# A change to a kernel

A Trainium2 kernel in raw Bass. Each change is traced through the code before it is run; then its result is given, and at the end why.

## The inputs

From the reference program:

~~~python
kernel_name = 'mk_prb_d1_jaxref_r4_488456'
_drawn_inputs = setup_inputs
def setup_inputs(seed: int=0):
    np.random.seed(seed)
    _w = jnp.asarray
    def _L0_attn_setup():
        import jax, jax.numpy as jnp
        import numpy as np
        B, L, D = (4, 1024, 256)
        LN_EPS = 1e-05
        SCAN_EPS = 1e-08
        key = jax.random.key(seed)
        ks = jax.random.split(key, 5)
        s = 1.0 / np.sqrt(D)
        return {'X': jax.random.normal(ks[0], (B, L, D), dtype=jnp.float32), 'Wa': jax.random.normal(ks[1], (D, D), dtype=jnp.float32) * s, 'ba': jnp.zeros((D,), dtype=jnp.float32), 'Wb': jax.random.normal(ks[2], (D, D), dtype=jnp.float32) * s, 'bb': jnp.zeros((D,), dtype=jnp.float32), 'Wc': jax.random.normal(ks[3], (D, D), dtype=jnp.float32) * s, 'bc': jnp.zeros((D,), dtype=jnp.float32), 'gamma': jnp.ones((D,), dtype=jnp.float32), 'beta': jnp.zeros((D,), dtype=jnp.float32), 'h0': jax.random.normal(ks[4], (1, D), dtype=jnp.float32)}
    _L0_attn_in = _L0_attn_setup()
    def _L0_ffn_setup():
        import jax, jax.numpy as jnp
        import numpy as np
        EMB = 256
        FF = 4 * EMB
        def _ternary(w):
            scale = jnp.maximum(jnp.mean(jnp.abs(w)), 1e-08)
            w_t = jnp.clip(jnp.round(w / scale), -1.0, 1.0)
            return w + jax.lax.stop_gradient(w_t - w)
        key = jax.random.key(seed)
        kx, k1, k2, kb1, kb2 = jax.random.split(key, 5)
        x = jax.random.normal(kx, (4, 512, EMB), dtype=jnp.float32)
        lim1 = 1.0 / np.sqrt(EMB)
        lim2 = 1.0 / np.sqrt(FF)
        W1 = jax.random.uniform(k1, (FF, EMB), jnp.float32, -lim1, lim1)
        b1 = jax.random.uniform(kb1, (FF,), jnp.float32, -lim1, lim1)
        W2 = jax.random.uniform(k2, (EMB, FF), jnp.float32, -lim2, lim2)
        b2 = jax.random.uniform(kb2, (EMB,), jnp.float32, -lim2, lim2)
        return {'x': x, 'W1': W1, 'b1': b1, 'W2': W2, 'b2': b2}
    _L0_ffn_in = _L0_ffn_setup()
    _d = {'L0_attn_X': _L0_attn_in['X'], 'L0_attn_Wa': _L0_attn_in['Wa'], 'L0_attn_ba': _L0_attn_in['ba'], 'L0_attn_Wb': _L0_attn_in['Wb'], 'L0_attn_bb': _L0_attn_in['bb'], 'L0_attn_Wc': _L0_attn_in['Wc'], 'L0_attn_bc': _L0_attn_in['bc'], 'L0_attn_gamma': _L0_attn_in['gamma'], 'L0_attn_beta': _L0_attn_in['beta'], 'L0_attn_h0': _L0_attn_in['h0'], 'L0_ffn_W1': _L0_ffn_in['W1'], 'L0_ffn_b1': _L0_ffn_in['b1'], 'L0_ffn_W2': _L0_ffn_in['W2'], 'L0_ffn_b2': _L0_ffn_in['b2']}
    _x0 = _d['L0_attn_X']
    _d['L0_attn_X'] = jax.random.normal(jax.random.fold_in(jax.random.key(seed), 1), (4, 1024, 256), dtype=_x0.dtype)
    del _x0
    return _d
def setup_inputs(seed=0):
    import zlib
    import numpy as np
    out = dict(_drawn_inputs(seed))
    spreads = {'L0_attn_ba': (0.0, 0.8),
     'L0_attn_bb': (0.0, 2.0),
     'L0_attn_bc': (0.0, 2.0),
     'L0_attn_gamma': (1.0, 0.6),
     'L0_attn_beta': (0.0, 0.8)}
    factors = {'L0_attn_Wa': 8.0,
     'L0_attn_Wb': 8.0,
     'L0_attn_Wc': 8.0,
     'L0_attn_h0': 39.373,
     'L0_ffn_b1': 24.272,
     'L0_ffn_b2': 64.0}
    for name, (base, spread) in spreads.items():
        noise = np.random.default_rng([zlib.crc32(name.encode()), seed]).standard_normal(out[name].shape)
        drawn = base * np.exp(spread * noise) if base else spread * noise
        out[name] = jnp.asarray(drawn.astype(out[name].dtype))
    for name, factor in factors.items():
        out[name] = (out[name] * factor).astype(out[name].dtype)
    return out
~~~

## The kernel

This version passes the check below. Parts that the changes do not touch are left out, as marked.

~~~python
from contextlib import ExitStack
import concourse.bass as bass
from concourse import mybir
P = 128
ALU = mybir.AluOpType
ACT = mybir.ActivationFunctionType
AXIS = mybir.AxisListType
F32 = mybir.dt.float32
F16 = mybir.dt.float16
LN_EPS = 1e-5
SCAN_EPS = 1e-8
TERNARY_EPS = 1e-8
ROW_SCALE = 2.0**10
WEIGHT_SCALE = 2.0**6
PROJ_SCALE = ROW_SCALE * WEIGHT_SCALE
LOG_FLOOR = 2.0**-63
ROUNDER = 1.5 * 2.0**23
G_BUFFERS = 5
PIECES = 4
VECTOR_LOWS = (3, 6)
def build(nc, X, Wa, ba, Wb, bb, Wc, bc, gamma, beta, h0, W1, b1, W2, b2, out):
    TILES, L, D = X.shape
    FF = W1.shape[0]
    SUBS = L // P
    KB = D // P
    FB = FF // P
    HALF = L // 2
    HSUBS = SUBS // 2
    NPROJ = 3 * KB
    BN = 6
    PAIRS = SUBS // 2
    assert L == 1024 and KB == 2 and FB == 8 and D == 2 * P and FF == L and TILES >= 3
    PROJ_BIAS, STATE0, B2, B1 = 0, NPROJ, NPROJ + KB, NPROJ + 2 * KB
    NPAR = B1 + FB
    x_rows = X.rearrange("b (s p) d -> p b s d", p=P)
    out_rows = out.rearrange("b (s p) d -> p b s d", p=P)
    with ExitStack() as ctx:
        def sb(name, shape, dt=F32):
            return ctx.enter_context(nc.sbuf_tensor(name, shape, dt))
        def sem(name):
            return ctx.enter_context(nc.semaphore(name))
        slot = [ctx.enter_context(nc.psum_tensor(f"slot{i}", [P, L], F32)) for i in range(4)]
# ... lines 43 to 74 left out
        par = sb("par", [P, NPAR])
# ... lines 76 to 78 left out
        gamma_scaled = sb("gamma_scaled", [P, KB])
        beta_rows = sb("beta_rows", [P, D])
        beta_sums = sb("beta_sums", [P, NPROJ])
        abs_sums = sb("abs_sums", [P, 1 + KB])
# ... lines 83 to 89 left out
        def flat(t, a, b):
            return t[:, a:b, :].rearrange("p a b -> p (a b)")
# ... lines 92 to 97 left out
        w_beta = flat(state, 0, 2)[:, 0:NPROJ * D].rearrange("p (j d) -> p j d", d=D)
        piece_loaded = [sem(f"piece_loaded{i}") for i in range(PIECES)]
        x_loaded = [sem(f"x_loaded{i}") for i in range(TILES)]
        gamma_loaded = sem("gamma_loaded")
# ... lines 102 to 105 left out
        out_stored = sem("out_stored")
        pool_consts = sem("pool_consts")
        ident_started = sem("ident_started")
        ident_made = sem("ident_made")
        gamma_turned = sem("gamma_turned")
        gamma_ready = sem("gamma_ready")
        par_turned = sem("par_turned")
        par_ready = sem("par_ready")
        proj_turned = sem("proj_turned")
        proj_hi = sem("proj_hi")
        proj_lo = sem("proj_lo")
        par_scaled_made = sem("par_scaled_made")
        beta_loaded = sem("beta_loaded")
        beta_summed = sem("beta_summed")
        bias_ready = sem("bias_ready")
        abs_summed = sem("abs_summed")
        mean_abs = sem("mean_abs")
        mean_floored = sem("mean_floored")
        scale_ready = sem("scale_ready")
        w1_rounded = sem("w1_rounded")
        w1_ternary = sem("w1_ternary")
        w1_turned = [sem(f"w1_turned{h}") for h in range(2)]
        w2_rounded = sem("w2_rounded")
        w2_ternary = sem("w2_ternary")
        w2_turned = sem("w2_turned")
        bn_done = sem("bn_done")
        halves_done = sem("halves_done")
        moments_done = sem("moments_done")
        rsqrts_done = sem("rsqrts_done")
        shifts_done = sem("shifts_done")
        rsqrts_placed = sem("rsqrts_placed")
        zero_placed = sem("zero_placed")
        xn_done = sem("xn_done")
        zn_done = sem("zn_done")
        residual_done = sem("residual_done")
        z_turned = sem("z_turned")
        z_hi_first = sem("z_hi_first")
        z_lo_first = sem("z_lo_first")
        x_turned = sem("x_turned")
        x_hi_first = sem("x_hi_first")
        x_lo_first = sem("x_lo_first")
        z_hi_made = sem("z_hi_made")
        z_lo_made = sem("z_lo_made")
        x_hi_made = sem("x_hi_made")
        x_lo_made = sem("x_lo_made")
        z_hi_turned = sem("z_hi_turned")
        z_lo_turned = sem("z_lo_turned")
        x_hi_turned = sem("x_hi_turned")
        x_lo_turned = sem("x_lo_turned")
        first_gate_summed = sem("first_gate_summed")
        first_gate_done = sem("first_gate_done")
        gate_summed = sem("gate_summed")
        gate_done = sem("gate_done")
        decay_done = sem("decay_done")
        log_done = sem("log_done")
        keep_done = sem("keep_done")
        in_summed = sem("in_summed")
        read_summed = sem("read_summed")
        balance_done = sem("balance_done")
        term_done = sem("term_done")
        state_done = sem("state_done")
        read_done = sem("read_done")
        mixed_done = sem("mixed_done")
        up_summed = sem("up_summed")
        gelu_done = sem("gelu_done")
        g_hi_done = sem("g_hi_done")
        g_lo_done = sem("g_lo_done")
        vector_lo_done = sem("vector_lo_done")
        down_summed = sem("down_summed")
        out_done = sem("out_done")
        block = ctx.enter_context(nc.Block())
        def tile_rows(t, first, n):
            at = (t * SUBS + first) * D
            return rows[:, at:at + n * D]
        def last_block(t, s):
            return t == TILES - 1 and s == SUBS - 1
        def wait_low(engine, n):
            a, b = VECTOR_LOWS
            if n > a:
                engine.wait_ge(vector_lo_done, min(n, b) - a)
            engine.wait_ge(g_lo_done, n if n <= a else max(n - b, 0) + a)
        def block_sums(t, s):
            return slot[2][:, 0:D] if last_block(t, s) else pair_sums(s // 2)[:, s % 2 * D:(s % 2 + 1) * D]
        def first_gate(h, e):
            return slot[e][:, 0:HALF] if h == 0 else slot[2][:, e * HALF:(e + 1) * HALF]
        def zero_column(t):
            return slot[0 if t == 0 else 2][:, 0:1]
        in_slot, read_slot = slot[2], slot[3]
        x_turn_slot = (slot[3], slot[1])
        turned_first = [slot[0][:, k * D:(k + 1) * D] for k in range(KB)]
        turned_rest = [slot[k][:, HALF:L] for k in range(KB)]
        def pair_sums(i):
            return slot[i // 2][:, i % 2 * HALF:(i % 2 + 1) * HALF]
        @block.sync
        def _(sp):
            n = SUBS // PIECES
            for i in range(PIECES):
                sp.dma_start(tile_rows(0, i * n, n).rearrange("p (s d) -> p s d", d=D),
                             x_rows[:, 0, i * n:(i + 1) * n, :]).then_inc(piece_loaded[i], 16)
            sp.dma_start(w_proj[:, 0:KB, :], Wa.rearrange("(k p) d -> p k d", p=P)).then_inc(proj_loaded[0], 16)
            sp.wait_ge(piece_loaded[PIECES - 2], 16)
            sp.dma_start(beta_rows[:], beta.rearrange("(a d) -> a d", a=1).broadcast_to([P, D])).then_inc(beta_loaded, 16)
            for i, w in ((1, Wb), (2, Wc)):
                sp.dma_start(w_proj[:, i * KB:(i + 1) * KB, :],
                             w.rearrange("(k p) d -> p k d", p=P)).then_inc(proj_loaded[i], 16)
            sp.dma_start(w1_rows.rearrange("p (f d) -> p f d", d=D),
                         W1.rearrange("(f p) d -> p f d", p=P)).then_inc(w1_loaded, 16)
            for k in range(KB):
                sp.dma_start(w2_rows[:, k * FF:(k + 1) * FF], W2[k * P:(k + 1) * P, :]).then_inc(w2_loaded[k], 16)
            def load_x(t):
                sp.dma_start(tile_rows(t, 0, SUBS).rearrange("p (s d) -> p s d", d=D),
                             x_rows[:, t]).then_inc(x_loaded[t], 16)
            def turn_z(t):
                for src, dst, made, turned in ((z_hi_rows, z_hi[t % 2], z_hi_made, z_hi_turned),
                                               (z_lo_rows, z_lo[t % 2], z_lo_made, z_lo_turned)):
                    sp.wait_ge(made, t)
                    if t >= 2:
                        sp.wait_ge(read_summed, KB * (t - 1))
                    sp.dma_start_transpose(dst[:].rearrange("p s k q -> p (s k) q"), src[:]).then_inc(turned, 16)
            def turn_x_part(t, src, dst, made, turned):
                sp.wait_ge(up_summed, FB * t)
                sp.wait_ge(made, t)
                sp.dma_start_transpose(dst[:].rearrange("p s k q -> p (s k) q"), src[:]).then_inc(turned, 16)
            def turn_x_hi(t):
                turn_x_part(t, x_hi_rows, x_hi, x_hi_made, x_hi_turned)
            def turn_x_lo(t):
                turn_x_part(t, x_lo_rows, x_lo, x_lo_made, x_lo_turned)
            def store(t, s0, n, done):
                sp.wait_ge(out_done, done)
                sp.dma_start(out_rows[:, t, s0:s0 + n, :],
                             tile_rows(t, s0, n).rearrange("p (s d) -> p s d", d=D)).then_inc(out_stored, 16)
            sp.wait_ge(w1_loaded, 16)
            load_x(1)
            for h in range(2):
                sp.wait_ge(w1_ternary, h + 1)
                sp.dma_start_transpose(w1T[:, h * FB // 2:(h + 1) * FB // 2].rearrange("p f k q -> p (f k) q"),
                                       w1_tern[:, h * L:(h + 1) * L]).then_inc(w1_turned[h], 16)
            load_x(2)
            for k in range(KB):
                sp.wait_ge(w2_ternary, k + 1)
                sp.dma_start_transpose(w2T[:, :, k * P:(k + 1) * P], w2_tern[:, k * FF:(k + 1) * FF]
                                       ).then_inc(w2_turned, 16)
            load_x(3)
            turn_z(1)
            turn_x_hi(1)
            turn_x_lo(1)
            for t in range(TILES):
                for i in range(PAIRS):
                    if last_block(t, 2 * i + 1):
                        store(t, 2 * i, 1, PAIRS * TILES)
                        store(t, 2 * i + 1, 1, PAIRS * TILES + 1)
                    else:
                        store(t, 2 * i, 2, PAIRS * t + i + 1)
                if t + 2 < TILES:
                    turn_z(t + 2)
                    turn_x_hi(t + 2)
                    turn_x_lo(t + 2)
            sp.wait_ge(out_stored, 16 * (PAIRS * TILES + 1))
        @block.gpsimd
        def _(pool):
            nc.gpsimd.memset(ident[:], 0.0).then_inc(ident_started, 1)
            pool.wait_ge(ident_started, 1)
            nc.gpsimd.affine_select(out=ident[:], in_=ident[:], compare_op=ALU.not_equal, fill=1.0,
                                    base=0, pattern=[[-1, P]], channel_multiplier=1).then_inc(ident_made, 1)
            nc.gpsimd.memset(minus_half[:], -0.5).then_inc(pool_consts, 1)
            nc.gpsimd.memset(averager[:], 1.0 / (FF * D)).then_inc(pool_consts, 1)
            nc.gpsimd.memset(log_floor[:], LOG_FLOOR).then_inc(pool_consts, 1)
            def norm_rsqrts(t, c, done):
                pool.wait_ge(moments_done, done)
                nc.gpsimd.tensor_tensor(rsqrts[:, t, :, c], with_eps[:, t, :, c], minus_half[:, :, c],
                                        ALU.pow).then_inc(rsqrts_done, 1)
            def second_norm(t):
                pool.wait_ge(rsqrts_done, t + 2)
                pool.wait_ge(moments_done, 4 * t + 8)
                pool.wait_ge(z_hi_made, t - 1)
                pool.wait_ge(z_lo_made, t - 1)
                for s in range(SUBS):
                    nc.gpsimd.tensor_scalar(zn[:, s, :], tile_rows(t, s, 1), minus_mean[:, t, s:s + 1],
                                            rsqrts[:, t, 1, s:s + 1], ALU.add, ALU.mult).then_inc(zn_done, 1)
            def residuals(t):
                pool.wait_ge(rsqrts_done, t + 2)
                pool.wait_ge(moments_done, 4 * t + 8)
                nc.gpsimd.tensor_scalar(growth[:, t, :], rsqrts[:, t, 0, :], 1.0, 1.0, ALU.add, ALU.mult).then_inc(shifts_done, 1)
                nc.gpsimd.tensor_tensor(shift[:, t, :], minus_mean[:, t, :], rsqrts[:, t, 0, :],
                                        ALU.mult).then_inc(shifts_done, 1)
                pool.wait_ge(shifts_done, 2 * t + 2)
                pool.wait_ge(xn_done, SUBS * t + SUBS)
                pool.wait_ge(zn_done, SUBS * t + SUBS)
                for s in range(SUBS):
                    r = tile_rows(t, s, 1)
                    nc.gpsimd.tensor_scalar(r, r, growth[:, t, s:s + 1], shift[:, t, s:s + 1],
                                            ALU.mult, ALU.add).then_inc(residual_done, 1)
            def first_norm(t):
                pool.wait_ge(rsqrts_done, t + 2)
                pool.wait_ge(moments_done, 4 * t + 8)
                if t == 1:
                    pool.wait_ge(x_turned, 2)
                for s in range(SUBS):
                    nc.gpsimd.tensor_scalar(xn[:, s, :], tile_rows(t, s, 1), minus_mean[:, t, s:s + 1],
                                            rsqrts[:, t, 0, s:s + 1], ALU.add, ALU.mult).then_inc(xn_done, 1)
            def keep_of(e):
                pool.wait_ge(balance_done, e + 1)
                nc.gpsimd.tensor_scalar(keep[:, e, :], keep[:, e, :], 0.5, 0.5, ALU.mult, ALU.add).then_inc(keep_done, 1)
            def ternary(m, rows_of, tern, rounded, done):
                pool.wait_ge(scale_ready, m + 1)
                for h in range(2):
                    w = rows_of[:, h * L:(h + 1) * L]
                    nc.gpsimd.tensor_scalar(w, w, per_scale[:, m:m + 1], ROUNDER, ALU.mult, ALU.add).then_inc(rounded, 1)
                    pool.wait_ge(rounded, 2 * h + 1)
                    nc.gpsimd.tensor_scalar(w, w, ROUNDER + 1.0, ROUNDER - 1.0, ALU.min, ALU.max).then_inc(rounded, 1)
                    pool.wait_ge(rounded, 2 * h + 2)
                    nc.gpsimd.tensor_scalar(tern[:, h * L:(h + 1) * L], w, -ROUNDER, 1.0,
                                            ALU.add, ALU.mult).then_inc(done, 1)
            def low_gelu(t, f):
                pool.wait_ge(g_hi_done, FB * t + f + 1)
                if t >= 1 and f == 0:
                    pool.wait_ge(down_summed, PAIRS * t)
                if t == 0 and f < 2:
                    pool.wait_ge(w1_turned[f], 16)
                if t == 0 and f == 6:
                    pool.wait_ge(w2_turned, 16 * KB)
                nc.gpsimd.tensor_tensor(g_lo[:, f, :], gelu[:, f % G_BUFFERS, :], g_hi[:, f, :],
                                        ALU.subtract).then_inc(g_lo_done, 1)
# ... lines 329 to 354 left out
        def _(act):
# ... lines 356 to 362 left out
            def high_weights(src, j0, j1, n):
                act.wait_ge(proj_turned, n)
                for k in range(KB):
                    nc.scalar.activation(w_hi[:, k, j0 * P:j1 * P], src[k], ACT.Copy,
                                         scale=gamma_scaled[:, k:k + 1]).then_inc(proj_hi, 1)
            def high_first(h, turned, src, dst, done):
                act.wait_ge(turned, h + 1)
                nc.scalar.activation(dst[:, h * HSUBS:(h + 1) * HSUBS].rearrange("p s k q -> p (s k q)"), src[:], ACT.Copy,
                                     scale=ROW_SCALE).then_inc(done, 1)
            def magnitude_sums(i, w, out, loaded):
                act.wait_ge(loaded, 16)
                if i:
                    act.wait_ge(abs_summed, 1)
                nc.scalar.activation(out, w, ACT.Abs, accum_out=abs_sums[:, i:i + 1]).then_inc(abs_summed, 1)
            act.wait_ge(gamma_ready, 1)
            high_weights(turned_first, 0, KB, 1)
            high_first(0, z_turned, slot[2], z_hi[0], z_hi_first)
            high_weights(turned_rest, KB, NPROJ, 2)
            high_first(1, z_turned, slot[3], z_hi[0], z_hi_first)
            magnitude_sums(0, w1_rows, magnitudes, w1_loaded)
            def first_gates():
                act.wait_ge(bias_ready, 1)
                for h in range(2):
                    for e in range(KB):
                        act.wait_ge(first_gate_summed, KB * h + e + 1)
                        mm = nc.scalar.activation(gate[0][:, e, h * HALF:(h + 1) * HALF], first_gate(h, e), ACT.Sigmoid,
                                                  bias=bias_gate[:, e:e + 1], scale=1.0 / PROJ_SCALE)
                        mm.then_inc(gate_done if h == 1 else first_gate_done, 1)
            def gates(t):
                for e in range(KB):
                    act.wait_ge(gate_summed, KB * (t - 1) + e + 1)
                    if t == 1:
                        act.wait_ge(w2_ternary, 2)
                    if t >= 2:
                        act.wait_ge(state_done, KB * (t - 2) + e + 1)
                    nc.scalar.activation(gate[t % 2][:, e, :], slot[2 + e][:], ACT.Sigmoid, bias=bias_gate[:, e:e + 1],
                                         scale=1.0 / PROJ_SCALE).then_inc(gate_done, 1)
            def log(t, e):
                act.wait_ge(decay_done, KB * t + e + 1)
                nc.scalar.activation(keep[:, e, :], keep[:, e, :], ACT.Ln, bias=log_floor[:, 0:1],
                                     scale=1.0 / SCAN_EPS).then_inc(log_done, 1)
            def keeps(t):
                for e in range(KB):
                    act.wait_ge(log_done, KB * t + e + 1)
                    nc.scalar.activation(keep[:, e, :], keep[:, e, :], ACT.Sigmoid).then_inc(keep_done, 1)
            def balance(e):
                act.wait_ge(log_done, e + 1)
                nc.scalar.activation(keep[:, e, :], keep[:, e, :], ACT.Tanh, scale=0.5).then_inc(balance_done, 1)
            def high_z(t):
                act.wait_ge(zn_done, SUBS * t + SUBS)
                if t >= 2:
                    act.wait_ge(z_hi_turned, 16 * (t - 1))
                nc.scalar.activation(z_hi_rows[:], zn[:].rearrange("p s d -> p (s d)"), ACT.Copy,
                                     scale=ROW_SCALE).then_inc(z_hi_made, 1)
            def high_x(t):
                act.wait_ge(xn_done, SUBS * t + SUBS)
                if t >= 2:
                    act.wait_ge(x_hi_turned, 16 * (t - 1))
                    act.wait_ge(x_lo_made, t - 1)
                nc.scalar.activation(x_hi_rows[:], xn[:].rearrange("p s d -> p (s d)"), ACT.Copy,
                                     scale=ROW_SCALE).then_inc(x_hi_made, 1)
            def g_high(t, f):
                act.wait_ge(gelu_done, FB * t + f + 1)
                if t >= 1 and f == 0:
                    act.wait_ge(down_summed, PAIRS * t)
                nc.scalar.copy(g_hi[:, f, :], gelu[:, f % G_BUFFERS, :]).then_inc(g_hi_done, 1)
            def mixed(t, e):
                act.wait_ge(read_done, KB * t + e + 1)
                nc.scalar.activation(state[:, e, :], state[:, e, :], ACT.Identity, bias=par[:, B2 + e:B2 + e + 1],
                                     scale=1.0 / (PROJ_SCALE * PROJ_SCALE)).then_inc(mixed_done, 1)
            first_gates()
            high_first(0, x_turned, x_turn_slot[0], x_hi, x_hi_first)
            for k in range(KB):
                half = slice(k * FF, (k + 1) * FF)
                magnitude_sums(1 + k, w2_rows[:, half], magnitudes[:, half], w2_loaded[k])
            high_first(1, x_turned, x_turn_slot[1], x_hi, x_hi_first)
            for e in range(KB):
                log(0, e)
            for t in range(TILES):
                for f in range(FB):
                    act.wait_ge(up_summed, FB * t + f + 1)
                    n = FB * t + f - G_BUFFERS + 1
                    if n > 0:
                        wait_low(act, n)
                    nc.scalar.activation(gelu[:, f % G_BUFFERS, :], slot[f % 2][:], ACT.Gelu,
                                         bias=par[:, B1 + f:B1 + f + 1], scale=1.0 / ROW_SCALE).then_inc(gelu_done, 1)
                    if t == 0 and f < KB:
                        balance(f)
                    elif t == 0 and f < G_BUFFERS:
                        g_high(t, f - KB)
                        if f == G_BUFFERS - 1:
                            g_high(t, f - 1)
                    elif f >= 1:
                        g_high(t, f - 1)
                    if t + 1 < TILES and f == (5 if t == 0 else 1):
                        high_z(t + 1)
                    if 1 <= t < TILES - 1 and f == 3:
                        high_x(t + 1)
                    if t >= 1 and f == 4:
                        mixed(t, 0)
                g_high(t, FB - 1)
                if t == 0:
                    high_x(1)
                    mixed(0, 0)
                mixed(t, 1)
                if t + 1 < TILES:
                    gates(t + 1)
                    for e in range(KB):
                        log(t + 1, e)
                    keeps(t + 1)
        @block.tensor
        def _(pe):
            def half_subs(half):
                return slice(half * HSUBS, (half + 1) * HSUBS)
            def turn_weights(dst, i0, i1):
                n = (i1 - i0) * KB
                for i in range(i0, i1):
                    pe.wait_ge(proj_loaded[i], 16)
                for k in range(KB):
                    for j in range(n):
                        mm = nc.tensor.transpose(dst[k][:, j * P:(j + 1) * P],
                                                 w_proj[:, i0 * KB + j, k * P:(k + 1) * P], ident[:])
                mm.then_inc(proj_turned, 1)
            def turn_half(h, src, dst, turned):
                for s in range(HSUBS):
                    for k in range(KB):
                        mm = nc.tensor.transpose(dst[:, (s * KB + k) * P:(s * KB + k + 1) * P],
                                                 src[:, h * HSUBS + s, k * P:(k + 1) * P], ident[:])
                mm.then_inc(turned, 1)
            def average_magnitude(i0, i1, dst):
                pe.wait_ge(abs_summed, i1)
                for i in range(i0, i1):
                    mm = nc.tensor.matmul(dst, averager[:], abs_sums[:, i:i + 1], start=(i == i0), stop=(i == i1 - 1))
                mm.then_inc(mean_abs, 1)
            def project(t, dst, j):
                hi, lo = z_hi[t % 2], z_lo[t % 2]
                passes = [(w, z, k) for w, z in ((w_hi, hi), (w_lo, hi), (w_hi, lo)) for k in range(KB)]
                for n, (w, z, k) in enumerate(passes):
                    for half in range(2):
                        c = slice(half * HALF, (half + 1) * HALF)
                        mm = nc.tensor.matmul(dst[:, c], w[:, k, j * P:(j + 1) * P], z[:, half_subs(half), k, :],
                                              start=(n == 0), stop=(n == len(passes) - 1))
                return mm
            def project_gates_half(h):
                for e, low_z in ((0, False), (1, False), (0, True), (1, True)):
                    if low_z:
                        pe.wait_ge(z_lo_first, h + 1)
                        if h == 1 and e == 0:
                            average_magnitude(0, 1, slot[3][:, 0:1])
                    for n, (w, z) in enumerate(((w_hi, z_lo[0]),) if low_z else ((w_hi, z_hi[0]), (w_lo, z_hi[0]))):
                        for k in range(KB):
                            mm = nc.tensor.matmul(first_gate(h, e), w[:, k, e * P:(e + 1) * P], z[:, half_subs(h), k, :],
                                                  start=(not low_z and n == 0 and k == 0), stop=(low_z and k == KB - 1),
                                                  skip_group_check=True)
                    if low_z:
                        mm.then_inc(first_gate_summed, 1)
            def keep_warm(n):
                still = averager[:].bitcast(F16)
                for _ in range(n):
                    nc.tensor.matmul(slot[3][:, 0:D], still[:, 0:P], still, start=True, stop=True)
            pe.wait_ge(ident_made, 1)
            pe.wait_ge(gamma_loaded, 16)
            nc.tensor.transpose(slot[0][:, HALF:HALF + KB], gamma_rows[:], ident[0:KB, 0:KB]).then_inc(gamma_turned, 1)
            pe.wait_ge(pool_consts, 2)
            keep_warm(18)
            pe.wait_ge(par_loaded, 16 * 6)
            nc.tensor.transpose(slot[1][:, 0:NPAR], par_rows[:], ident[0:NPAR, 0:NPAR]).then_inc(par_turned, 1)
            keep_warm(8)
            turn_weights(turned_first, 0, 1)
            keep_warm(7)
            pe.wait_ge(zn_done, HSUBS)
            turn_half(0, zn, slot[2], z_turned)
            pe.wait_ge(gamma_ready, 1)
            turn_weights(turned_rest, 1, 3)
            pe.wait_ge(zn_done, SUBS)
            turn_half(1, zn, slot[3], z_turned)
            pe.wait_ge(proj_lo, KB)
            pe.wait_ge(par_ready, 1)
            pe.wait_ge(z_hi_first, 1)
            project_gates_half(0)
            pe.wait_ge(z_hi_first, 2)
            project_gates_half(1)
            pe.wait_ge(xn_done, HSUBS)
            pe.wait_ge(mean_floored, 1)
            turn_half(0, xn, x_turn_slot[0], x_turned)
            pe.wait_ge(xn_done, SUBS)
            pe.wait_ge(first_gate_done, KB)
            pe.wait_ge(proj_lo, 2 * KB)
            turn_half(1, xn, x_turn_slot[1], x_turned)
            pe.wait_ge(gate_done, KB)
            project(0, in_slot, KB).then_inc(in_summed, 1)
            average_magnitude(1, 1 + KB, slot[0][:, HALF:HALF + 1])
            pe.wait_ge(x_lo_first, 1)
            project(0, read_slot, 2 * KB).then_inc(read_summed, 1)
            def up(t, f):
                if f < 2:
                    if t == 0:
                        pe.wait_ge(w1_turned[0], 16)
                        pe.wait_ge(x_hi_first, 2)
                        if f == 0:
                            pe.wait_ge(decay_done, KB)
                            pe.wait_ge(mean_floored, 2)
                        else:
                            pe.wait_ge(x_lo_first, 2)
                    else:
                        pe.wait_ge(x_hi_turned, 16 * t)
                        pe.wait_ge(x_lo_turned, 16 * t)
                        pe.wait_ge(out_done, PAIRS * (t - 1) + 2 * (f + 1))
                else:
                    pe.wait_ge(gelu_done, FB * t + f - 1)
                if t == 0 and f == FB // 2:
                    pe.wait_ge(w1_turned[1], 16)
                dst = slot[f % 2]
                passes = [(k, n) for k in range(KB) for n in range(2)]
                if t == 0 and f == 0:
                    passes = [(k, n) for n in range(2) for k in range(KB)]
                for k, n in passes:
                    if t == 0 and f == 0 and (k, n) == (0, 1):
                        pe.wait_ge(x_lo_first, 2)
                    for half in range(2):
                        c = slice(half * HALF, (half + 1) * HALF)
                        mm = nc.tensor.matmul(dst[:, c], w1T[:, f, k, :], (x_hi, x_lo)[n][:, half_subs(half), k, :],
                                              start=(k == 0 and n == 0), stop=(k == KB - 1 and n == 1))
                mm.then_inc(up_summed, 1)
            def turn_mixed(t, s):
                for e in range(KB):
                    mm = nc.tensor.matmul(block_sums(t, s)[:, e * P:(e + 1) * P], state[:, e, s * P:(s + 1) * P], ident[:],
                                          start=False, stop=(e == KB - 1), is_transpose=True, skip_group_check=True)
                return mm
            def down(t, s, f, g):
                opens = g is g_hi and f == 0 and (s % 2 == 0 or last_block(t, s))
                return nc.tensor.matmul(block_sums(t, s), g[:, f, s * P:(s + 1) * P], w2T[:, f, :], start=opens,
                                        stop=False, skip_group_check=True)
            def project_in(t, e):
                if e == 0:
                    pe.wait_ge(decay_done, KB * t + KB)
                else:
                    pe.wait_ge(state_done, KB * t + 1)
                project(t, in_slot, KB + e).then_inc(in_summed, 1)
            def project_read(t, e):
                if e == 0:
                    pe.wait_ge(gate_done, KB * t + 2)
                    if t + 1 < TILES:
                        pe.wait_ge(xn_done, SUBS * (t + 2))
                else:
                    pe.wait_ge(read_done, KB * t + 1)
                    if t == 0:
                        pe.wait_ge(zn_done, 2 * SUBS)
                project(t, read_slot, 2 * KB + e).then_inc(read_summed, 1)
            def project_gates(t):
                pe.wait_ge(z_hi_turned, 16 * t)
                pe.wait_ge(z_lo_turned, 16 * t)
                for e in range(KB):
                    pe.wait_ge((state_done, read_done)[e], KB * t)
                    project(t, slot[2 + e], e).then_inc(gate_summed, 1)
            for t in range(TILES):
                for f in range(FB):
                    up(t, f)
                    if t >= 1 and f == 1:
                        project_in(t, 0)
                    elif t >= 1 and f == 3:
                        project_read(t, 0)
                    if f == 5:
                        project_in(t, 1)
                    if f == (6 if t == 0 else 5):
                        project_read(t, 1)
                if 1 <= t < TILES - 1:
                    project_gates(t + 1)
                if t == 0:
                    pe.wait_ge(w2_turned, 16 * KB)
                for h in range(2):
                    pe.wait_ge(gelu_done, FB * t + FB - 1 + h)
                    if last_block(t, (h + 1) * HSUBS - 1):
# ... lines 636 to 652 left out
        def _(dve):
            ALL = slice(0, SUBS)
            def statistics(t, s0=0, s1=SUBS):
                for s in range(s0, s1):
                    if t == 0:
                        if s % (SUBS // PIECES) == 0:
                            dve.wait_ge(piece_loaded[s // (SUBS // PIECES)], 16)
                    elif s == 0:
                        dve.wait_ge(x_loaded[t], 16)
                    nc.vector.bn_stats(bn[:, s, :], tile_rows(t, s, 1)).then_inc(bn_done, 1)
# ... lines 663 to 681 left out
            def norm(dst, which, t, s, done):
                nc.vector.tensor_scalar(dst[:, s, :], tile_rows(t, s, 1), minus_mean[:, t, s:s + 1],
                                        rsqrts[:, t, which, s:s + 1], ALU.add, ALU.mult).then_inc(done, 1)
            def low_gelu(f):
                dve.wait_ge(g_hi_done, f + 1)
                nc.vector.tensor_tensor(g_lo[:, f, :], gelu[:, f % G_BUFFERS, :], g_hi[:, f, :],
                                        ALU.subtract).then_inc(vector_lo_done, 1)
            def second_norm():
                dve.wait_ge(rsqrts_done, 3)
                dve.wait_ge(read_done, 1)
                nc.vector.tensor_copy(read_slot[:, 0:SUBS], rsqrts[:, 1, 1, :]).then_inc(rsqrts_placed, 1)
                dve.wait_ge(rsqrts_placed, 1)
                dve.wait_ge(moments_done, 12)
                dve.wait_ge(z_turned, 2)
                for s in range(SUBS):
                    nc.vector.scalar_tensor_tensor(zn[:, s, :], tile_rows(1, s, 1), minus_mean[:, 1, s:s + 1],
                                                   read_slot[:, s:s + 1].broadcast_to([P, D]),
                                                   ALU.add, ALU.mult).then_inc(zn_done, 1)
            def first_norm(t):
                dve.wait_ge(rsqrts_done, t + 2)
                dve.wait_ge(gate_done, KB * t)
                nc.vector.tensor_copy(read_slot[:, 0:SUBS], rsqrts[:, t, 0, :]).then_inc(rsqrts_placed, 1)
                dve.wait_ge(rsqrts_placed, t)
                dve.wait_ge(moments_done, 4 * t + 8)
                dve.wait_ge(x_hi_made, t - 1)
                dve.wait_ge(x_lo_made, t - 1)
                for s in range(SUBS):
                    nc.vector.scalar_tensor_tensor(xn[:, s, :], tile_rows(t, s, 1), minus_mean[:, t, s:s + 1],
                                                   read_slot[:, s:s + 1].broadcast_to([P, D]),
                                                   ALU.add, ALU.mult).then_inc(xn_done, 1)
            def low_weights(src, j0, j1, n):
                for k in range(KB):
                    dve.wait_ge(proj_hi, n + (KB if n == 0 else k + 1))
                    nc.vector.scalar_tensor_tensor(w_lo[:, k, j0 * P:j1 * P], src[k],
                                                   gamma_scaled[:, k:k + 1], w_hi[:, k, j0 * P:j1 * P],
                                                   ALU.mult, ALU.subtract).then_inc(proj_lo, 1)
            def low_first(h, hi, lo, src, hi_done, done):
                dve.wait_ge(hi_done, h + 1)
                c = slice(h * HSUBS, (h + 1) * HSUBS)
                nc.vector.scalar_tensor_tensor(lo[:, c].rearrange("p s k q -> p (s k q)"), src[:], ROW_SCALE,
                                               hi[:, c].rearrange("p s k q -> p (s k q)"),
                                               ALU.mult, ALU.subtract).then_inc(done, 1)
            def low_rows(lo, hi, of, made, made_count, turned, turned_count, done):
                dve.wait_ge(made, made_count)
                if turned_count > 0:
                    dve.wait_ge(turned, turned_count)
                nc.vector.scalar_tensor_tensor(lo[:], of[:].rearrange("p s d -> p (s d)"), ROW_SCALE, hi[:],
                                               ALU.mult, ALU.subtract).then_inc(done, 1)
            def low_z(t):
                low_rows(z_lo_rows, z_hi_rows, zn, z_hi_made, t, z_lo_turned, 16 * (t - 1), z_lo_made)
            def low_x(t):
                dve.wait_ge(xn_done, SUBS * t + SUBS)
                low_rows(x_lo_rows, x_hi_rows, xn, x_hi_made, t, x_lo_turned, 16 * (t - 1), x_lo_made)
            def sum_beta(j0, j1):
                for j in range(j0, j1):
                    if j % KB == 0:
                        dve.wait_ge(proj_loaded[j // KB], 16)
                    nc.vector.scalar_tensor_tensor(w_beta[:, j, :], w_proj[:, j, :], 1.0, beta_rows[:], ALU.mult, ALU.mult,
                                                   accum_out=beta_sums[:, j:j + 1]).then_inc(beta_summed, 1)
            def bias_of_gate():
                dve.wait_ge(beta_summed, KB)
                nc.vector.tensor_tensor(bias_gate[:], beta_sums[:, 0:KB], par[:, PROJ_BIAS:PROJ_BIAS + KB],
                                        ALU.add).then_inc(bias_ready, 1)
            def biases_scaled():
                dve.wait_ge(beta_summed, NPROJ)
                dve.wait_ge(par_scaled_made, 1)
                nc.vector.scalar_tensor_tensor(bias_scaled[:, KB:NPROJ], beta_sums[:, KB:NPROJ], PROJ_SCALE,
                                               par_scaled[:, KB:NPROJ], ALU.mult, ALU.add).then_inc(bias_ready, 1)
            def scale(m, mean):
                dve.wait_ge(mean_abs, m + 1)
                nc.vector.tensor_scalar(scales[:, m:m + 1], mean, TERNARY_EPS, None, ALU.max).then_inc(mean_floored, 1)
                dve.wait_ge(mean_floored, m + 1)
                nc.vector.reciprocal(per_scale[:, m:m + 1], scales[:, m:m + 1]).then_inc(scale_ready, 1)
            def place_zero(t):
                dve.wait_ge(gate_done, KB * t + 1)
                nc.vector.memset(zero_column(t), 0.0).then_inc(zero_placed, 1)
                dve.wait_ge(zero_placed, t + 1)
            def decay(t, e):
                dve.wait_ge(gate_done, KB * t + e + 1)
                if t >= 1:
                    dve.wait_ge(term_done, KB * (t - 1) + e + 1)
                nc.vector.tensor_tensor_scan(keep[:, e, :], gate[t % 2][:, e, :],
                                             zero_column(t).broadcast_to([P, L]), 1.0,
                                             ALU.mult, ALU.add).then_inc(decay_done, 1)
            def term(t, e):
                n = KB * t + e + 1
                dve.wait_ge(in_summed, n)
                dve.wait_ge(keep_done, n)
                bias = bias_scaled[:, KB + e:KB + e + 1]
                nc.vector.scalar_tensor_tensor(in_slot[:], in_slot[:], bias, keep[:, e, :],
                                               ALU.add, ALU.mult).then_inc(term_done, 1)
            def advance(t, e):
                n = KB * t + e + 1
                dve.wait_ge(term_done, n)
                if t >= 1:
                    dve.wait_ge(down_summed, PAIRS * t)
                nc.vector.tensor_tensor_scan(state[:, e, :], gate[t % 2][:, e, :], in_slot[:],
                                             par_scaled[:, STATE0 + e:STATE0 + e + 1], ALU.mult, ALU.add).then_inc(state_done, 1)
            def read(t, e):
                n = KB * t + e + 1
                dve.wait_ge(state_done, n)
                dve.wait_ge(read_summed, n)
                nc.vector.scalar_tensor_tensor(state[:, e, :], read_slot[:],
                                               bias_scaled[:, 2 * KB + e:2 * KB + e + 1], state[:, e, :],
                                               ALU.add, ALU.mult).then_inc(read_done, 1)
            def finish(t, i):
                dve.wait_ge(residual_done, SUBS * t + 2 * i + 2)
                dve.wait_ge(down_summed, PAIRS * t + i + 1)
                if last_block(t, 2 * i + 1):
                    for b in range(2):
                        dve.wait_ge(down_summed, PAIRS * t + i + 1 + b)
                        r = tile_rows(t, 2 * i + b, 1)
                        nc.vector.tensor_tensor(r, block_sums(t, 2 * i + b), r, ALU.add).then_inc(out_done, 1)
                else:
                    r = tile_rows(t, 2 * i, 2)
                    nc.vector.tensor_tensor(r, pair_sums(i), r, ALU.add).then_inc(out_done, 1)
            dve.wait_ge(gamma_turned, 1)
            nc.vector.tensor_scalar(gamma_scaled[:], slot[0][:, HALF:HALF + KB], WEIGHT_SCALE, None,
                                    ALU.mult).then_inc(gamma_ready, 1)
            for h in range(2):
                statistics(0, h * HSUBS, (h + 1) * HSUBS)
                moments(0, h, HSUBS * (h + 1), slice(h * HSUBS, (h + 1) * HSUBS))
            for h in range(2):
                dve.wait_ge(rsqrts_done, h + 1)
                for s in range(h * HSUBS, (h + 1) * HSUBS):
                    norm(zn, 1, 0, s, zn_done)
                if h == 0:
                    dve.wait_ge(par_turned, 1)
                    nc.vector.tensor_copy(par[:], slot[1][:, 0:NPAR]).then_inc(par_ready, 1)
                    dve.wait_ge(beta_loaded, 16)
                    sum_beta(0, KB)
            low_weights(turned_first, 0, KB, 0)
            dve.wait_ge(par_ready, 1)
            bias_of_gate()
            nc.vector.tensor_scalar(par_scaled[:], par[:, PROJ_BIAS:STATE0 + KB], PROJ_SCALE, None,
                                    ALU.mult).then_inc(par_scaled_made, 1)
            low_first(0, z_hi[0], z_lo[0], slot[2], z_hi_first, z_lo_first)
            sum_beta(KB, NPROJ)
            low_first(1, z_hi[0], z_lo[0], slot[3], z_hi_first, z_lo_first)
            low_weights(turned_rest, KB, NPROJ, KB)
            scale(0, slot[3][:, 0:1])
            place_zero(0)
            decay(0, 0)
            low_first(0, x_hi, x_lo, x_turn_slot[0], x_hi_first, x_lo_first)
            scale(1, slot[0][:, HALF:HALF + 1])
            decay(0, 1)
            low_first(1, x_hi, x_lo, x_turn_slot[1], x_hi_first, x_lo_first)
            biases_scaled()
            statistics(1)
            moments(1, 2, 2 * SUBS)
            dve.wait_ge(bias_ready, 2)
            for t in range(TILES):
                if t >= 1:
                    finish(t - 1, PAIRS - 1)
                else:
                    term(0, 0)
                    advance(0, 0)
                    read(0, 0)
                if t == 0:
                    second_norm()
                elif t + 1 < TILES:
                    first_norm(t + 1)
                if t >= 1:
                    term(t, 0)
                    advance(t, 0)
                    read(t, 0)
                    if t + 1 < TILES:
                        low_z(t + 1)
                term(t, 1)
                advance(t, 1)
                read(t, 1)
                if t == 0:
                    low_z(1)
                    for f in range(*VECTOR_LOWS):
                        low_gelu(f)
                if t + 2 < TILES:
                    statistics(t + 2)
                if t + 1 < TILES:
                    low_x(t + 1)
                if t >= 1 and t + 2 < TILES:
                    moments(t + 2, t + 3, SUBS * (t + 3))
                if t + 1 < TILES:
                    place_zero(t + 1)
                    for e in range(KB):
                        decay(t + 1, e)
                if t == 0:
                    moments(2, 3, SUBS * 3)
                for i in range(PAIRS - 1):
                    finish(t, i)
            finish(TILES - 1, PAIRS - 1)
_INS = ["L0_attn_X", "L0_attn_Wa", "L0_attn_ba", "L0_attn_Wb", "L0_attn_bb", "L0_attn_Wc", "L0_attn_bc",
        "L0_attn_gamma", "L0_attn_beta", "L0_attn_h0", "L0_ffn_W1", "L0_ffn_b1", "L0_ffn_W2", "L0_ffn_b2"]
def kernel(**inputs):
    import numpy as _np
    import concourse.bacc as _bacc
    from concourse import mybir as _mybir
    from concourse.bass_utils import run_bass_kernel_spmd as _run
    nc = _bacc.Bacc("TRN2", target_bir_lowering=False, num_devices=1)
    arrays, args = {}, []
    for name in _INS:
        a = _np.ascontiguousarray(inputs[name])
        arrays[f"in_{name}_dram"] = a
        args.append(nc.dram_tensor(f"in_{name}_dram", a.shape, _mybir.dt.from_np(a.dtype), kind="ExternalInput").ap())
    shape = inputs["L0_attn_X"].shape
    args.append(nc.dram_tensor("out_dram", shape, _mybir.dt.float32, kind="ExternalOutput").ap())
    build(nc, *args)
    r = _run(nc, [arrays], core_ids=[0])
    return r.results[0]["out_dram"]
~~~

## The check

Each version is built for the chip and then run in the instruction-level simulator with its race detector on. The run must end, and the outputs must be finite and agree with the reference within bounds. A version can fail by a data race, a semaphore race, a deadlock, NaN or inf, wrong values, a read of memory that it has not written, or a refusal by the build. The simulator fills memory that was never written with NaN and refuses most reads of bytes that still belong to an earlier tile.

## Change 1, to the kernel above

~~~diff
--- before.py
+++ after.py
@@ -203,11 +203,11 @@
                 sp.dma_start(tile_rows(0, i * n, n).rearrange("p (s d) -> p s d", d=D),
                              x_rows[:, 0, i * n:(i + 1) * n, :]).then_inc(piece_loaded[i], 16)
             sp.dma_start(w_proj[:, 0:KB, :], Wa.rearrange("(k p) d -> p k d", p=P)).then_inc(proj_loaded[0], 16)
-            sp.wait_ge(piece_loaded[PIECES - 2], 16)
-            sp.dma_start(beta_rows[:], beta.rearrange("(a d) -> a d", a=1).broadcast_to([P, D])).then_inc(beta_loaded, 16)
+            sp.wait_ge(piece_loaded[PIECES - 3], 16)
             for i, w in ((1, Wb), (2, Wc)):
                 sp.dma_start(w_proj[:, i * KB:(i + 1) * KB, :],
                              w.rearrange("(k p) d -> p k d", p=P)).then_inc(proj_loaded[i], 16)
+            sp.dma_start(beta_rows[:], beta.rearrange("(a d) -> a d", a=1).broadcast_to([P, D])).then_inc(beta_loaded, 16)
             sp.dma_start(w1_rows.rearrange("p (f d) -> p f d", d=D),
                          W1.rearrange("(f p) d -> p f d", p=P)).then_inc(w1_loaded, 16)
             for k in range(KB):
@@ -532,6 +532,7 @@
             keep_warm(7)
             pe.wait_ge(zn_done, HSUBS)
             turn_half(0, zn, slot[2], z_turned)
+            keep_warm(3)
             pe.wait_ge(gamma_ready, 1)
             turn_weights(turned_rest, 1, 3)
             pe.wait_ge(zn_done, SUBS)
@@ -808,14 +809,14 @@
                 if h == 0:
                     dve.wait_ge(par_turned, 1)
                     nc.vector.tensor_copy(par[:], slot[1][:, 0:NPAR]).then_inc(par_ready, 1)
-                    dve.wait_ge(beta_loaded, 16)
-                    sum_beta(0, KB)
-            low_weights(turned_first, 0, KB, 0)
+                    low_weights(turned_first, 0, KB, 0)
             dve.wait_ge(par_ready, 1)
-            bias_of_gate()
             nc.vector.tensor_scalar(par_scaled[:], par[:, PROJ_BIAS:STATE0 + KB], PROJ_SCALE, None,
                                     ALU.mult).then_inc(par_scaled_made, 1)
             low_first(0, z_hi[0], z_lo[0], slot[2], z_hi_first, z_lo_first)
+            dve.wait_ge(beta_loaded, 16)
+            sum_beta(0, KB)
+            bias_of_gate()
             sum_beta(KB, NPROJ)
             low_first(1, z_hi[0], z_lo[0], slot[3], z_hi_first, z_lo_first)
             low_weights(turned_rest, KB, NPROJ, KB)
@@ -823,8 +824,8 @@
             place_zero(0)
             decay(0, 0)
             low_first(0, x_hi, x_lo, x_turn_slot[0], x_hi_first, x_lo_first)
+            decay(0, 1)
             scale(1, slot[0][:, HALF:HALF + 1])
-            decay(0, 1)
             low_first(1, x_hi, x_lo, x_turn_slot[1], x_hi_first, x_lo_first)
             biases_scaled()
             statistics(1)
~~~

### Trace

1. The hunks, in order.
 - Sync queue: the wait before the later loads becomes `piece_loaded[1]` >= 16 (it was `piece_loaded[2]`), and the `beta_rows` DMA moves behind the Wb and Wc loads.
 - PE: `keep_warm(3)` is added after `turn_half(0, zn, slot[2], z_turned)`, writing `slot[3][:, 0:256]`.
 - DVE: `low_weights(turned_first, 0, KB, 0)` moves between the fourth and fifth `norm`. The `beta_loaded` wait, `sum_beta(0, KB)` and `bias_of_gate()` move behind `low_first(0, z...)`.
 - DVE: `decay(0, 1)` now precedes `scale(1, slot[0][:, HALF:HALF + 1])`.

2. Does the sync queue lose an ordering? Pieces 0..3 have one semaphore each, and `statistics` at s = 0, 2, 4, 6 waits for `piece_loaded[s // 2]` itself. The wait on piece 2 therefore protected no printed reader. `beta_loaded` still receives a single 16, and DVE waits for 16 before `sum_beta(0, KB)`, the first reader of `beta_rows`. The changed wait is for a DMA that the same queue issues earlier, with no wait before it, so the queue cannot stall for ever there. The definition of `w1_rows` is in left-out lines; its load still has its own `w1_loaded`.

3. Does `keep_warm(3)` hit live data? Each slot is 4 KiB per partition, two banks, and the write lands in bank 0 of slot[3]. Its operand `averager` was written before `pe.wait_ge(pool_consts, 2)`, given that Pool makes `minus_half`, then `averager`. Earlier writers of slot[3] are the PE's own dummy matmuls. The next is `turn_half(1, zn, slot[3], z_turned)`, later on PE, whose PSUM writes land in issue order. ACT reads slot[3] in `high_first(1, ...)` only after `z_turned` >= 2, and DVE after `z_hi_first` >= 2. The z_turned increment of half 0 hangs on its transpose in slot[2]. No reader is open when the dummy matmuls run.

4. Can `low_weights` at h = 0 block for ever? With n = 0 both trips wait for `proj_hi` >= 2. ACT supplies those after `gamma_ready` >= 1, which DVE issued before statistics, and `proj_turned` >= 1. PE reaches `turn_weights(turned_first, 0, 1)` after gamma, constants, `par_loaded` and `proj_loaded[0]`, ahead of its first `zn_done` wait. Thus no norm of half 1 is needed. The ACT lines before this are partly left out; nothing printed makes them depend on half 1.

5. Which banks does it touch? `turned_first` is slot[0] columns 0..511, bank 0. Waiting for both ACT reads ends ACT's use of that bank. Meanwhile PE may transpose `turned_rest` into columns 512..1023 of slots 0 and 1, which are the other banks. The next PE write to slot[0] bank 0 is `project_gates_half(0)`, after `proj_lo` >= 2. `gamma_scaled`, written by DVE, reaches this reader through gamma_ready, ACT and proj_hi. `w_lo` is released to PE by the same two increments.

6. Are par and the gate bias still ordered? `dve.wait_ge(par_ready, 1)` stays ahead of both the `par_scaled` instruction and the moved `bias_of_gate()`. The latter waits for `beta_summed` >= 2, and only j = 0, 1 have been issued by then, so exactly those increments meet it. `bias_ready` becomes 1 here; ACT `first_gates` waits for it. Later j = 2..5 bring beta_summed to 6 for `biases_scaled`, which raises bias_ready to 2.

7. Could the later beta sum close a cycle? Before it, DVE needs `z_hi_first` >= 1: ACT gets z_turned = 1 from PE after four norms. PE's first gate half needs z_lo_first = 1, which is issued ahead of the beta wait. `proj_loaded[0]` and `beta_loaded` depend only on DMAs. The chain moves forward.

8. Does delaying writes to `w_beta` (columns 0..511 of state) meet another user? The `magnitudes` definition is left out. The printed users of state, `advance` and `read`, come after `biases_scaled`, hence after beta_summed = 6. PE and ACT use state later still, behind read_done or mixed_done. Printed lines give no overlap.

9. The swap: `decay(0, 1)` waits for `gate_done` >= 2 and reads `slot[0][:, 0:1]`, bank 0. PE's `average_magnitude(1, 3, slot[0][:, HALF:HALF + 1])` writes bank 1, possibly at the same time, harmlessly. `up(0, 0)` overwrites both banks only after `decay_done` >= 2 and `mean_floored` >= 2. Both gates come from ACT `first_gates`, which needs neither scale(1) nor x_lo_first. Then mean_abs = 2 arrives after PE's in-projection and ACT's three sums, none waiting for scale(1).

10. Weighing: operands and arithmetic are unchanged, and each moved read keeps its producer. The riskiest new access is DVE's early read of slot[0] bank 0 beside ACT and PE; `dve.wait_ge(proj_hi, n + (KB if n == 0 else k + 1))` and the bank split close it. The forecast is a pass, with residual doubt over left-out aliases.

Verdict before the run: it passes the check (chance of passing: 92 in 100).

### Result

The version passed the check. It also gave the right result on a Trainium2 chip.

## Why change 1 passed

A near version failed with a data race:

~~~text
RaceCondition: Single-core race (core 0)
READ(par) without proper synchronization with prior op WRITE(par) which is DVE instruction #30, but this READ is only synchronized with DVE instructions through #25.
Prior Instruction I-2119 : DVE TensorCopy wait:S[par_turned]>=1 out=[dt.float32@par_set:[[18, 128], [1, 18]]] in=[dt.float32@slot1_set:[[1024, 128], [1, 18]]]  update:S[par_ready]++1
[cut]
~~~

From that version to this one:

~~~diff
--- before.py
+++ after.py
@@ -811,4 +811,5 @@
                     nc.vector.tensor_copy(par[:], slot[1][:, 0:NPAR]).then_inc(par_ready, 1)
                     low_weights(turned_first, 0, KB, 0)
+            dve.wait_ge(par_ready, 1)
             nc.vector.tensor_scalar(par_scaled[:], par[:, PROJ_BIAS:STATE0 + KB], PROJ_SCALE, None,
                                     ALU.mult).then_inc(par_scaled_made, 1)
@@ -816,5 +817,4 @@
             dve.wait_ge(beta_loaded, 16)
             sum_beta(0, KB)
-            dve.wait_ge(par_ready, 1)
             bias_of_gate()
             sum_beta(KB, NPROJ)
~~~

The easiest place to break was DVE's own read of `par`. `nc.vector.tensor_copy(par[:], slot[1][:, 0:NPAR])` writes it, and the `par_scaled` `tensor_scalar` reads it after the moved `low_weights`. `dve.wait_ge(par_ready, 1)` stands before that read, and the later `bias_of_gate()` is covered by the same wait.

The near version put that wait only before `bias_of_gate()`. The message names the write, DVE instruction #30, and says the read was ordered only through #25. The reader is likely `par_scaled`, the first DVE instruction to read `par`. The moved `low_weights` waits for `proj_hi`, whose printed chain goes back through `gamma_ready`, not `par_ready`, so neither program order nor that wait covers #30. The bound of #25 likely comes from the second `rsqrts_done` wait; the code of `moments` is left out.

The deciding rule is in the message, and the Trainium skill's VectorE page agrees: the DRAIN does not make a same-engine read-after-write safe, and AWS's compiler treats one as needing a semaphore.

The rest holds: `proj_hi` >= 2 covers `w_hi`, `beta_loaded` >= 16 covers `beta_rows`, and `keep_warm(3)` precedes `turn_half(1, zn, slot[3], z_turned)` on PE. The near version on a chip: not run.

The trace in hindsight. Step 6 decided it: it placed `dve.wait_ge(par_ready, 1)` ahead of both DVE readers of `par`. Steps 3, 5 and 9 closed the PSUM risks with counts that recount correctly: `turned_first` fills columns 0..511, and `turned_rest` fills 512..1023 of slots 0 and 1.

Step 10 ranked the early read of slot[0] as riskiest, while the near run shows the `par` wait was the more fragile point.

Steps 2, 4 and 8 rested partly on left-out lines (`w1_rows`, the start of the ACT block, `magnitudes`); the pass settles those doubts for the simulator, and the chip run gave the right result.

To carry over. When DVE work is moved around a small copied operand, check that a wait on the copy's own semaphore, or an explicit drain, precedes its first later DVE reader; waits on other semaphores count only if their chain passes through that copy or a later DVE compute instruction.
